# A change to a kernel

A Trainium2 kernel in raw Bass. Each change is traced through the code before it is run; then its result is given, and at the end why.

## The inputs

From the reference program:

~~~python
kernel_name = 'mk_seq_postln_d1_jaxref_r8_57fcf7'
~~~

The reference program's inputs, by name, type and shape:

~~~text
L0_attn_x: float32 [8, 1024, 128]
L0_attn_W_up: float32 [128, 512]
L0_attn_conv_w: float32 [4, 256]
L0_attn_conv_b: float32 [256]
L0_attn_Wq: float32 [64, 4, 4]
L0_attn_Wk: float32 [64, 4, 4]
L0_attn_Wv: float32 [64, 4, 4]
L0_attn_W_ig: float32 [768, 4]
L0_attn_b_ig: float32 [4]
L0_attn_W_fg: float32 [768, 4]
L0_attn_b_fg: float32 [4]
L0_attn_norm_w: float32 [256]
L0_attn_skip: float32 [256]
L0_attn_W_down: float32 [256, 128]
L0_ffn_gate_w: float32 [16, 128]
L0_ffn_ws_in: float32 [128, 128]
L0_ffn_vs_in: float32 [128, 128]
L0_ffn_ws_out: float32 [128, 128]
L0_ffn_e_win: float32 [16, 128, 64]
L0_ffn_e_vin: float32 [16, 128, 64]
L0_ffn_e_wout: float32 [16, 64, 128]
~~~

## The kernel

This version passes the check below. Parts that the changes do not touch are left out, as marked.

~~~python
from contextlib import ExitStack
import concourse.bass as bass
from concourse import mybir
F32 = mybir.dt.float32
F32R = mybir.dt.float32r
BF16 = mybir.dt.bfloat16
ALU = mybir.AluOpType
ACT = mybir.ActivationFunctionType
AX = mybir.AxisListType
P = 128
EPS_MIX = 1e-6
EPS_LN = 1e-5
NEG = -1e30
def mixer_moe_block(nc, x, W_up, conv_w, conv_b, Wq, Wk, Wv, W_ig, b_ig, W_fg, b_fg, norm_w, skip,
                    W_down, gate_w, ws_in, vs_in, ws_out, e_win, e_vin, e_wout, out):
    B, S, E = x.shape
    INNER = W_up.shape[1] // 2
    NH = b_ig.shape[0]
    DH = INNER // NH
    DV = DH + 1
    TAPS = conv_w.shape[0]
    HALO = TAPS - 1
    NP = INNER // P
# ... lines 24 to 26 left out
    G = 512
    NC = G // P
    HALVES = S // G
    NG = B * HALVES
    CS = S // P
    R = B * NH
# ... lines 33 to 35 left out
    assert E == P and INNER == 2 * P and DH == 64 and NH == 4 and HX == 64 and HALVES == 2
    x_g = x.rearrange("b (f k p) e -> (b f) p k e", f=HALVES, p=P)
    out_g = out.rearrange("b (f k p) e -> (b f) p k e", f=HALVES, p=P)
    xact_d = nc.dram_tensor("xact_scratch", [NG, P, 2 * NP * G], F32).ap()
    xt_d = nc.dram_tensor("xt_scratch", [NG, P, G], F32).ap()
    max_d = nc.dram_tensor("max_scratch", [NG, NH, G], F32).ap()
    inter_d = nc.dram_tensor("inter_scratch", [NG, NH, G], F32).ap()
    decay_d = nc.dram_tensor("decay_scratch", [NH, B, CS], F32).ap()
    with ExitStack() as ctx:
# ... lines 45 to 52 left out
        bank = [ctx.enter_context(nc.psum_tensor(f"bank{i}", [P, 512], F32)) for i in range(8)]
# ... lines 54 to 71 left out
        g_pad = sb("g_pad", [P, NP + 1, 2, 2 * R - NH])
        g_v = sb("g_v", [P, NP, 2 * NH])
        w_val = sb("w_val", [P, INNER])
        a_tok = sb("a_tok", [P, B, HALVES, NC, NH])
        w_tok = sb("w_tok", [P, B, HALVES, NC, NH])
# ... lines 77 to 101 left out
        vals = sb("vals", [P, NC, NH, DV])
        max_b = sb("max_b", [P, NH, G])
        D = sb("D", [P, 2, 2, 2, NP, P])
        C = sb("C", [P, 2, 2, NP, P])
        inter_w = sb("inter_w", [P, NP, G])
        keys = sb("keys", [P, 2, INNER])
        qs = sb("qs", [P, NP, G])
        state = sb("state", [P, NP, 2 * DV])
        kept = sb("kept", [P, NP, 2 * DV])
# ... lines 111 to 115 left out
        end_rows = sb("end_rows", [R, NC, 2, HALVES])
        carry_rows = sb("carry_rows", [R, CS + 1])
# ... lines 118 to 122 left out
        rows_decay = sb("rows_decay", [R, CS])
        end_max = sb("end_max", [R, CS])
# ... lines 125 to 130 left out
        u_sb = sb("u_sb", [P, NC, NH, DV])
        sq = sb("sq", [P, 2, NH, DH])
# ... lines 133 to 139 left out
        hn = sb("hn", [P, NC, INNER])
# ... lines 141 to 152 left out
        w_up = sb1("w_up", [P, 2 * INNER])
        qkv_block = sb1("qkv_block", [P, 3, NP, P])
        rows = sb1("rows", [8, INNER])
        v_center = sb1("v_center", [P, NP, P])
        w_up_t = sb1("w_up_t", [P, NP, P])
        up_hi = sb1("up_hi", [P, 2 * INNER], F32R)
        up_lo = sb1("up_lo", [P, 2 * INNER], F32R)
# ... lines 160 to 228 left out
        keytok_mm, keytok_out = sems("keytok_mm", 2), sems("keytok_out", 2)
        u_mm, u_out = sems("u_mm", NC), sems("u_out", NC)
        upd_mm, kept_done, state_done = sems("upd_mm", NC), sems("kept_done", NC), sems("state_done", NC)
# ... lines 232 to 242 left out
        logit_mm, ge_done = sem("logit_mm"), sem("ge_done")
        route = sem("route")
        combT_mm, combT_out = sem("combT_mm"), sem("combT_out")
        hin_mm, vin_mm = sem("hin_mm"), sem("vin_mm")
        silu_done, h1_done = sem("silu_done"), sem("h1_done")
        bc_mm, h2_done = sem("bc_mm"), sem("h2_done")
        o_mm = sem("o_mm")
        z2_done, st2_done, mv2_done, ve2_done = sem("z2_done"), sem("st2_done"), sem("mv2_done"), sem("ve2_done")
        rs2_done = sem("rs2_done")
        out_done = sem("out_done")
        def nth(g, per, i):
            return g * per + i + 1
        def alone(eng):
# ... lines 256 to 266 stand in the diff
        def back_bank(s, n):
            return (bank[1][:, 0:256], bank[1][:, 256:512], bank[2][:, 0:256])[n] if s else \
                (bank[0][:, 0:256], bank[2][:, 0:256], bank[1][:, 0:256])[n]
        def taps_by(b, n):
            if isinstance(b, int) and b >= EARLY:
                return EARLY * NP * TAPS + (b - EARLY) * NP * HALO + (n - 1 if n else 0) * NP
            return b * NP * TAPS + n * NP
        def late_half(h):
            return EARLY + h // HALVES, h % HALVES
        def batches(s):
            return slice(s * EARLY, (s + 1) * EARLY)
        def prev(eng, s, g, per=1):
            if isinstance(g, int) and g == 0:
                return
            eng.wait_ge(s, g * per)
        def prev2(eng, s, f):
            eng.wait_ge(s, f + 1)
        @block.sync
        def _(sp):
# ... lines 286 to 313 left out
            def phase1(b):
                first, last = isinstance(b, int) and b == 0, isinstance(b, int) and b == B - 1
                for f in range(HALVES):
# ... lines 317 to 325 left out
                    elif not first:
# ... lines 327 to 330 left out
            with sp.Fori(FFN_DMAS // HALVES, EARLY) as b:
# ... lines 332 to 350 left out
            def load_inter(g):
                for par in range(2):
                    sp.dma_start(inter_w[par * DH:(par + 1) * DH],
                                 inter_d[g].rearrange("(p two) t -> two p t", two=2)[par].partition_broadcast(DH)
# ... lines 355 to 359 left out
            def store_rows(dram, rows, s, f, part):
                by_chunk = dram.rearrange("(b f) h (k t) -> f k b h t", f=HALVES, k=NC)
                n = R // 2
                for k in range(NC):
                    r = k * R + part * n
                    sp.dma_start(by_chunk[f, k, batches(part)], rows[r:r + n, f]).then_inc(s, 16)
            def store_decay(part):
                n = R // 2
                sp.wait_ge(act_scan, part * ACT_SCAN + SCAN_DECAY_EXP)
                sp.dma_start(decay_d.rearrange("h b c -> b h c")[batches(part)], rows_decay[part * n:(part + 1) * n]
                             ).then_inc(decay_stored, 16)
            def load_decay(part):
                sp.wait_ge(decay_stored, 16 * (part + 1))
                c = slice(part * EARLY * CS, (part + 1) * EARLY * CS)
                for par in range(2):
                    for p in range(NP):
                        sp.dma_start(decay[par * DH:(par + 1) * DH, p, c],
                                     decay_d[2 * p + par, batches(part)].rearrange("b c -> (b c)").partition_broadcast(DH)
                                     ).then_inc(decay_in, 16)
            def store_maxima(part, f):
                sp.wait_ge(dve_scan, part * DVE_SCAN + SCAN_MAX)
                sp.wait_ge(act_scan, part * ACT_SCAN + SCAN_INTER)
                store_rows(max_d, run_max, max_stored, f, part)
                store_rows(inter_d, rows_inter, rows_stored, f, part)
# ... lines 384 to 387 left out
            sp.wait_ge(xact_stored[0], 16 * EARLY)
            load_xa(0)
            load_z(0)
            sp.dma_start(x_res[:], x_g[0]).then_inc(x_res_in, 16)
            store_xact(EARLY - 1, 1)
            late(1, False)
            store_decay(0)
            store_maxima(0, 1)
            load_decay(0)
            late_xact(1)
            late(2)
            store_maxima(0, 0)
            sp.wait_ge(xt_stored[1], 16 * EARLY)
# ... lines 401 to 407 stand in the diff
                        sp.wait_ge(xt_stored[i], 16 * B)
                        sp.wait_ge(xact_stored[i], 16 * B)
                sp.wait_ge(arg_sub, nth(g, 4, 3))
                if not (isinstance(g, int) and g == NG - 1):
                    load_max(g + 1)
                    if first:
                        late(3)
                    sp.wait_ge(val_mm[1], g + 1)
                    sp.dma_start(xT2[:], xt_d[g + 1]).then_inc(xT_in, 16)
                    sp.wait_ge(qs_done, g + 1)
                    load_inter(g + 1)
                    if first:
                        late(4)
                    elif isinstance(g, int) and g == 2:
                        store_decay(1)
                        store_maxima(1, 0)
                        store_maxima(1, 1)
                        load_decay(1)
                    sp.wait_ge(skip_done, nth(g, NP, NP - 1))
                    sp.wait_ge(score_mm[1][1], g + 1)
                    load_xa(g + 1)
                    if first:
                        late(5)
                        late(6)
                    for p in range(NP):
                        sp.wait_ge(hs_done[p], g + 1)
                    load_z(g + 1)
                    if first:
                        late(7)
                if f is not None:
                    store(f)
                if not (isinstance(g, int) and g == NG - 1):
                    sp.wait_ge(y1_done, g + 1)
                    sp.dma_start(x_res[:], x_g[g + 1]).then_inc(x_res_in, 16)
                if first:
                    late_xact(LATE)
# ... lines 444 to 449 left out
            groups(sp, mix, store, ready)
            sp.wait_ge(out_stored, 16 * NG)
        @block.gpsimd
        def _(pool):
            pool.memset(ident[:], 0.0).then_inc(pool_const, 1)
            pool.memset(block_mask[:], 1.0).then_inc(pool_const, 1)
            pool.memset(center[:], -1.0 / DH).then_inc(pool_const, 1)
# ... lines 457 to 465 left out
            pool.affine_select(out=center[:, 0:DH], in_=center[:, 0:DH], compare_op=ALU.is_ge, fill=0.0,
                               base=DH - 1, pattern=[[0, DH]], channel_multiplier=-1).then_inc(pool_const, 1)
            pool.affine_select(out=center[:, DH:P], in_=center[:, DH:P], compare_op=ALU.is_ge, fill=0.0,
                               base=-DH, pattern=[[0, DH]], channel_multiplier=1).then_inc(pool_const, 1)
# ... lines 470 to 472 left out
            pool.tensor_tensor(center[:], center[:], ident[:], ALU.add).then_inc(pool_const, 1)
# ... lines 474 to 476 left out
            for m in range(3):
                for s in range(NP):
                    i = pool.tensor_tensor(qkv_block[:, m, s].rearrange("p (b d) -> p b d", d=QD), mask,
                                           qkv_small[:, m, s].unsqueeze(1).to_broadcast([P, P // QD, QD]), ALU.mult)
            i.then_inc(blocks_made, 1)
            halves = pair_f[:].rearrange("r j (t m) -> r j t m", t=P // HX)
            for part in range(2):
                pool.affine_select(out=halves, in_=halves, compare_op=ALU.not_equal, fill=1.0, base=-NX * part,
                                   pattern=[[-2, NJ], [-1, 2], [0, HX]], channel_multiplier=1).then_inc(pool_const, 1)
                pool.wait_ge(pool_const, CONSTS + 1 + part)
# ... lines 487 to 493 left out
            pool.memset(vals[:, :, :, DH:DV], 1.0).then_inc(phase2_const, 1)
            masked = pool.to_reg(NEG)
            def args(g, kp):
                if kp == 0:
                    pool.wait_ge(max_in, 16 * (g + 1))
                a_g = a_tok[:].rearrange("p b f k h -> p (b f) k h")[:, bass.ds(g, 1)].rearrange("p g k h -> p (g k) h")
                for par in range(2):
                    prev(pool, C_done[kp][par], g)
                    pool.tensor_tensor(
                        D[:, kp, par],
                        a_g.rearrange("p k (s two) -> p two k s", two=2)[:, par, 2 * kp:2 * kp + 2]
                        .unsqueeze(3).to_broadcast([P, 2, NP, P]),
                        max_b[:].rearrange("p (s two) (k t) -> p two k s t", two=2, k=NC)[:, par, 2 * kp:2 * kp + 2],
                        ALU.subtract).then_inc(arg_sub, 1)
                for par in range(2):
                    pool.wait_ge(arg_sub, nth(g, 4, 2 * kp + par))
                    alone(pool)
                    d = D[:, kp, par].rearrange("p k s t -> p (k s) t")
                    pool.affine_select(out=d, in_=d, compare_op=ALU.is_ge, fill=masked, base=0,
                                       pattern=[[0, 2 * NP], [1, P]], channel_multiplier=-1).then_inc(arg_masked, 1)
            def power(dst, src, s):
                pool.tensor_tensor(dst, src, half[:, 0:NC], ALU.pow).then_inc(s, 1)
            def weigh_queries(g):
                pool.wait_ge(xa_in, 16 * (g + 1))
# ... lines 518 to 532 stand in the diff
                    if k < NP:
                        pool.tensor_scalar(mixed[:, k], xa[:, k], vecs[:, k, VS:VS + 1], None, ALU.mult
                                           ).then_inc(skip_done, 1)
                    if k in (1, 2) and not (isinstance(g, int) and g == NG - 1):
                        args(g + 1, k - 1)
                for kp in range(2):
                    c = slice(2 * kp, 2 * kp + 2)
                    pool.wait_ge(nrm_done[3], nth(g, 2, kp))
                    pool.tensor_tensor(r_h[:, c].rearrange("p k h -> p (k h)"), var_h[:, c].rearrange("p k h -> p (k h)"),
                                       half[:, 0:2 * NH], ALU.pow).then_inc(rh_done, 1)
                    pool.wait_ge(rh_done, nth(g, 2, kp))
                    pool.tensor_tensor(hn[:, c].rearrange("p k (h d) -> p (k h) d", d=DH),
                                       u_sb[:, c].rearrange("p k h d -> p (k h) d")[:, :, 0:DH],
                                       r_h[:, c].rearrange("p k h -> p (k h)").unsqueeze(2).to_broadcast([P, 2 * NH, DH]),
                                       ALU.mult).then_inc(hn_done, 1)
                if not (isinstance(g, int) and g == NG - 1):
                    weigh_queries(g + 1)
                pool.wait_ge(ve1_done, g + 1)
                power(rs1[:], ve1[:], rs1_done)
                if f is not None:
                    ffn(f)
# ... lines 554 to 556 left out
            pool.memset(state[:], 0.0).then_inc(phase2_const, 1)
# ... lines 558 to 569 left out
            groups(pool, mix, ffn, ready)
        @block.scalar
        def _(act):
# ... lines 573 to 590 left out
            def phase1(b):
                first = isinstance(b, int) and b == 0
                for f in range(HALVES):
                    if not first:
# ... lines 595 to 600 left out
                    if first:
# ... lines 602 to 608 left out
                    if f == 1:
                        phase1_xact(b, 0)
                        if first:
                            phase1_xt(1, 0)
                    elif not first:
# ... lines 614 to 617 left out
                    if not first:
# ... lines 619 to 622 left out
            def fold_parts():
                act.wait_ge(fold1_mm, 1)
                act.activation(w_key[:].rearrange("p s d -> p (s d)"), bank[5][:, 0:INNER], ACT.Copy, scale=DH ** -0.5)
                copy(v_center[:].rearrange("p s d -> p (s d)"), bank[5][:, INNER:])
                copy(w_up_t[:].rearrange("p s d -> p (s d)"), bank[6][:, 0:INNER])
                n8, small = 2 * NH * NP, bank[6][:, INNER:]
                copy(g_pad[:, 0:NP, :, R - NH:R], small[:, 0:n8].rearrange("p (s t h) -> p s t h", s=NP, t=2))
                copy(g_v[:].rearrange("p s d -> p (s d)"), small[:, n8:2 * n8])
                copy(w_gate[:], small[:, 2 * n8:2 * n8 + NX]).then_inc(fold1_out, 1)
            def fold_products():
                act.wait_ge(fold2_mm, 1)
                copy(w_val[:], bank[7][:, 0:INNER])
                copy(g_pad[:, NP, :, R - NH:R],
                     bank[7][:, INNER:INNER + 2 * NH].rearrange("p (t h) -> p t h", t=2)).then_inc(weights_ready, 1)
            def mix_front(g):
# ... lines 638 to 642 left out
                copy(vals[:, 0:2, :, 0:DH].rearrange("p k h d -> p (k h) d"),
                     bank[3][:].rearrange("p (q d) -> p q d", d=DH)).then_inc(val_out[0], 1)
            def decays(g):
                for q in range(4):
                    act.wait_ge(arg_masked, nth(g, 4, q))
                    d = D[:, q // 2, q % 2].rearrange("p k s t -> p (k s t)")
                    act.activation(d, d, ACT.Exp).then_inc(D_done, 1)
            def late_steps(k):
# ... lines 651 to 660 left out
                    late_z(4)
                elif k == 3:
                    late_xm(5)
                    late_xt(5)
                else:
                    late_xact(5)
                    late_z(5)
                    late_xm(6)
                    late_xt(6)
                    late_xact(6)
                    late_z(6)
                    late_xm(7)
                    late_xact(7)
# ... lines 674 to 680 stand in the diff
                        act.wait_ge(xact_stored[i], 16 * B)
                        act.wait_ge(xt_stored[i], 16 * B)
                if f is not None:
                    ffn_head(f)
                for j in range(NJ + 1):
                    if f is not None:
                        ffn_slot(f, j)
                    if second and j == SCAN_ENDS_SLOT:
                        scan_ends(1)
                    if j in U_SLOT:
                        k = U_SLOT[j]
                        if first:
                            late_steps(k)
                        act.wait_ge(u_mm[k], g + 1)
                        if k == 0:
                            prev(act, hn_done, g, 2)
                        copy(u_sb[:, k].rearrange("p h d -> p (h d)"), bank[3][:, 0:NH * DV]).then_inc(u_out[k], 1)
                        if k % 2:
                            c = slice(k - 1, k + 1)
                            act.wait_ge(u_out[k], g + 1)
                            if k == 1:
                                prev(act, ssq_done, g, 2)
                            else:
                                act.wait_ge(ssq_done, nth(g, 2, 0))
                            act.activation(sq[:].rearrange("p k h d -> p (k h) d"),
                                           u_sb[:, c].rearrange("p k h d -> p (k h) d")[:, :, 0:DH],
                                           ACT.Square).then_inc(sq_done, 1)
                last = isinstance(g, int) and g == NG - 1
                if first:
                    late_steps(NC)
                elif second:
                    scan_rows(1)
                if not last:
                    decays(g + 1)
                if not last:
                    mix_front(g + 1)
# ... lines 717 to 778 left out
            def scan_ends(s):
                act.wait_ge(ends_mm, s + 1)
                copy(end_rows[:].rearrange("r k t f -> r (k t f)"), ends_bank(s)[0:R, 0:NC * 2 * HALVES]).then_inc(act_scan, 1)
# ... lines 782 to 798 left out
            with act.Fori(1, EARLY) as b:
# ... lines 800 to 823 left out
            groups(act, mix, ffn, lambda: None)
        @block.vector
        def _(dve):
# ... lines 827 to 837 left out
            def tap(b, f, t):
                for p in range(NP):
                    a, src = acc[:, f, p], xm[:, f, p, t:t + G]
                    if t == 0:
# ... lines 842 to 846 left out
                        i = dve.tensor_scalar(a, src, vecs[:, p, 0:1], vecs[:, p, VB:VB + 1], ALU.mult, ALU.add)
                    else:
# ... lines 849 to 852 left out
                        i = dve.scalar_tensor_tensor(a, src, vecs[:, p, t:t + 1], a, ALU.mult, ALU.add)
# ... lines 854 to 874 left out
            with dve.Fori(1, EARLY) as b:
# ... lines 876 to 878 left out
            def scan_gates(s):
# ... lines 880 to 882 left out
                dve.tensor_scalar(flat_rows(min_f), bank[5][:, HALVES * P:], b_f[:], 0.0, ALU.add, ALU.min
                                  ).then_inc(dve_scan, 1)
                dve.tensor_scalar(flat_rows(pre_i), bank[5][:, 0:HALVES * P], b_i[:], None, ALU.add).then_inc(dve_scan, 1)
                if s == 0:
                    dve.memset(carry_rows[:, 0:1], NEG)
            def scan_chunks(s):
# ... lines 889 to 891 left out
                for f in range(HALVES):
                    i = dve.tensor_tensor_scan(lfc[:, f], min_f[:, f], log_f[:, f], 0.0, ALU.add, ALU.subtract)
# ... lines 894 to 903 left out
            def scan_carry(s):
# ... lines 905 to 909 left out
                for f in range(HALVES):
                    if f:
                        dve.wait_ge(dve_scan, d + 6 + f)
                    dve.tensor_tensor_scan(carry_rows[:, f * NC + 1:(f + 1) * NC + 1], by_chunk[:, 0, f], by_chunk[:, 1, f],
                                           carry_rows[:, f * NC:f * NC + 1], ALU.max, ALU.add).then_inc(dve_scan, 1)
# ... lines 915 to 920 left out
            def scan_maxima(s):
# ... lines 922 to 932 left out
                dve.tensor_scalar(neg_end[:], last_max, -1.0, None, ALU.mult).then_inc(dve_scan, 1)
                dve.tensor_tensor(flat_rows(rows_floor), flat_rows(lfc), flat_rows(run_max), ALU.add).then_inc(dve_scan, 1)
            def back(s, n):
                dve.wait_ge(back_mm, 2 * BACK if s else n + 1)
                d = (a_tok, w_tok, floor_tok)[n][:].rearrange("p b f k h -> p f k b h")
                rows = back_bank(s, n)[:, 0:CS * R].rearrange("p (f k b h) -> p f k b h", f=HALVES, k=NC, b=B)
                for f in range(HALVES):
                    if n == 2:
                        j = dve.tensor_scalar(d[:, f, :, batches(s)], rows[:, f, :, batches(s)], EPS_MIX, None, ALU.add)
# ... lines 942 to 960 left out
            dve.sem_inc(z2_done, 1)
            all_tok = lambda t: t[:].rearrange("p b f k h -> p (b f) (k h)")
            def of_group(t, g):
                return all_tok(t)[:, bass.ds(g, 1)].rearrange("p g (k h) -> p (g k) h", h=NH)
            def val_evac(g):
                dve.wait_ge(val_mm[1], g + 1)
                dve.tensor_copy(vals[:, 2:4, :, 0:DH].rearrange("p k h d -> p (k h) d"),
                                bank[0][:].rearrange("p (q d) -> p q d", d=DH)).then_inc(val_out[1], 1)
            def weigh_scores(g, kp):
                for par in range(2):
                    dve.wait_ge(D_done, nth(g, 4, 2 * kp + par))
                    dve.wait_ge(score_mm[kp][par], g + 1)
                    if kp:
                        dve.wait_ge(u_mm[1], g + 1)
# ... lines 975 to 993 stand in the diff
                dve.wait_ge(u_out[2 * kp + 1], g + 1)
                total = u_sb[:, c, :, DH]
                dve.scalar_tensor_tensor(nrm[:, c], total, -1.0, total, ALU.mult, ALU.max).then_inc(nrm_done[0], 1)
                dve.wait_ge(nrm_done[0], now)
                dve.scalar_tensor_tensor(nrm1[:, c], nrm[:, c], EPS_MIX, of_group(floor_tok, g)[:, c], ALU.add, ALU.max
                                         ).then_inc(nrm_done[1], 1)
                dve.wait_ge(nrm_done[1], now)
                dve.scalar_tensor_tensor(nrm2[:, c], nrm1[:, c], EPS_MIX, nrm1[:, c], ALU.mult, ALU.mult
                                         ).then_inc(nrm_done[2], 1)
                dve.wait_ge(sq_done, now)
                dve.tensor_reduce(ssq[:, c].rearrange("p k h -> p (k h)"), sq[:].rearrange("p k h d -> p (k h) d"),
                                  AX.X, ALU.add).then_inc(ssq_done, 1)
                dve.wait_ge(nrm_done[2], now)
                dve.wait_ge(ssq_done, now)
                dve.scalar_tensor_tensor(var_h[:, c], ssq[:, c], 1.0 / DH, nrm2[:, c], ALU.mult, ALU.add
                                         ).then_inc(nrm_done[3], 1)
            def gate_heads(g):
                dve.wait_ge(skip_done, nth(g, NP, NP - 1))
                dve.wait_ge(z_in, 16 * (g + 1))
                for p in range(NP):
                    dve.wait_ge(hnT_mm[p], g + 1)
                    dve.scalar_tensor_tensor(mixed[:, p], bank[1 + p][:], vecs[:, p, VN:VN + 1], mixed[:, p],
                                             ALU.mult, ALU.add).then_inc(mixed_done[p], 1)
                for p in range(NP):
                    dve.wait_ge(mixed_done[p], g + 1)
                    dve.tensor_tensor(mixed[:, p], mixed[:, p], silu_z[:, p], ALU.mult
                                      ).then_inc(hs_done[p], 1)
            flat = lambda t: t[:].rearrange("p k e -> p (k e)")
            def statistics(g, src, st, mv, ve, st_s, mv_s, ve_s):
# ... lines 1023 to 1031 left out
                dve.tensor_scalar(ve[:], mv[:, :, 1], EPS_LN, None, ALU.add).then_inc(ve_s, 1)
            def normalise(dst, src, mv, rs, s):
                for k in range(NC):
                    i = dve.tensor_scalar(dst[:, k], src[:, k], mv[:, k, 0:1], rs[:, k:k + 1], ALU.subtract, ALU.mult)
                i.then_inc(s, 1)
            def mixer_out(g):
                dve.wait_ge(down_mm, g + 1)
                dve.wait_ge(x_res_in, 16 * (g + 1))
                dve.tensor_tensor(flat(y1), bank[3][:], flat(x_res), ALU.add).then_inc(y1_done, 1)
                dve.wait_ge(y1_done, g + 1)
                statistics(g, y1, st1, mv1, ve1, st1_done, mv1_done, ve1_done)
            def mixer_norm(g):
                dve.wait_ge(rs1_done, g + 1)
                normalise(Y, y1, mv1, rs1, Y_done)
            def mix_front(g):
                val_evac(g)
                weigh_scores(g, 0)
            def scan_steps(g, j):
                if g == 1 and j == SCAN_CHUNKS_SLOT:
                    scan_chunks(1)
                elif g == 1 and j == SCAN_CARRY_SLOT:
                    scan_carry(1)
                elif g == 1 and j == SCAN_MAX_SLOT:
                    scan_maxima(1)
# ... lines 1056 to 1066 stand in the diff
                    if f is not None:
                        ffn_slot(f, j)
                    if isinstance(g, int):
                        scan_steps(g, j)
                    for what, arg in DVE_SLOT.get(j, ()):
                        if first:
                            late(LATE_STEPS.get((what, arg), 0))
                        if what == "route":
# ... lines 1075 to 1081 stand in the diff
                mixer_out(g)
                if first:
                    assert late_done[0] == LATE * TAPS, late_done[0]
                    scan_gates(1)
                if f is not None:
                    ffn_sum(f)
                mixer_norm(g)
                if not (isinstance(g, int) and g == NG - 1):
                    mix_front(g + 1)
                yT_low(g)
                if f is not None:
                    ffn_norm(f)
            def yT_low(f):
                dve.wait_ge(yT_hi_done, f + 1)
                dve.tensor_tensor(yT_lo[:], bank[7][:], yT_hi[:].bitcast(F32), ALU.subtract).then_inc(yT_lo_done, 1)
            def routing(f, part):
                def after(n):
                    dve.wait_ge(route, f * ROUTE + n)
                if part == 0:
                    dve.wait_ge(ge_done, f + 1)
                    dve.tensor_scalar(ge1[:], ge[:], 1.0, None, ALU.add).then_inc(route, 1)
                    after(1)
                    dve.reciprocal(gext[:, :, 0:NX], ge1[:]).then_inc(route, 1)
                elif part == 1:
# ... lines 1106 to 1117 left out
                elif part == 2:
# ... lines 1119 to 1121 left out
                    dve.tensor_reduce(csum[:], chosen[:], AX.X, ALU.add).then_inc(route, 1)
# ... lines 1123 to 1125 left out
                    dve.tensor_tensor(comb[:], chosen[:], crec[:].unsqueeze(2).to_broadcast([P, NC, NX]), ALU.mult
# ... lines 1127 to 1133 left out
            def ffn_slot(f, j):
                if j <= NJ:
# ... lines 1136 to 1140 left out
                    dve.tensor_tensor(dst[:, j % 2], s_in[:, j % 2], bank[5][:], ALU.mult).then_inc(h1_done, 1)
                if j >= 2:
                    dve.wait_ge(h1_done, nth(f, NJ + 1, j - 1))
                    dve.wait_ge(bc_mm, nth(f, NJ, j - 2))
                    dve.tensor_tensor(h2[:, (j - 1) % 2], h1[:, (j - 1) % 2], bank[6][:], ALU.mult).then_inc(h2_done, 1)
            def ffn_sum(f):
                dve.wait_ge(o_mm, f + 1)
                dve.tensor_tensor(flat(z2), bank[7][:], flat(Y), ALU.add).then_inc(z2_done, 1)
# ... lines 1149 to 1167 left out
            groups(dve, mix, ffn, lambda: None)
        @block.tensor
        def _(pe):
            pe.wait_ge(pool_const, IDENT)
            def fold_parts():
                pe.wait_ge(blocks_made, 1)
                pe.wait_ge(vec_out, 1)
                n8, small = 2 * NH * NP, bank[6][:, INNER:]
                for s in range(NP):
# ... lines 1177 to 1179 left out
                    pe.matmul(bank[5][:, INNER + s * P:INNER + (s + 1) * P], v, center[:], start=True, stop=True)
# ... lines 1181 to 1186 left out
            def fold_products():
# ... lines 1188 to 1190 left out
                for s in range(NP):
                    i = pe.matmul(bank[7][:, INNER:INNER + 2 * NH], w_up_t[:, s], g_v[:, s], start=(s == 0), stop=(s == NP - 1))
                i.then_inc(fold2_mm, 1)
            def gate_rows_of(b, f, group, data):
                for t in range(2):
                    for k in range(NC):
                        i = pe.matmul(bank[5][k * R:(k + 1) * R, (t * HALVES + f) * P:(t * HALVES + f + 1) * P],
                                      g_pad[:, group, t, R - NH * (b + 1):2 * R - NH * (b + 1)],
                                      data[:, k * P:(k + 1) * P], start=(b == f == t == 0 and group == NP),
                                      stop=(b in (EARLY - 1, B - 1)), skip_group_check=True)
# ... lines 1201 to 1259 left out
            def phase1(b):
                first = b == 0
                for f in range(HALVES):
                    if f == 0:
                        phase1_xt(b, 1)
                    elif not first:
# ... lines 1266 to 1269 left out
                    if first:
# ... lines 1271 to 1278 left out
                    if first and f == 1:
                        fold_products()
                    phase1_up(b, f, NP + 1)
                    if not first:
# ... lines 1283 to 1308 left out
            def mix_values(g):
                pe.wait_ge(xT_in, 16 * (g + 1))
                prev(pe, y1_done, g)
                prev(pe, state_done[NC - 1], g)
                for i in range(2):
                    for k in range(2):
                        c = 2 * i + k
                        ins = pe.matmul(bank[3 if i == 0 else 0][:, k * INNER:(k + 1) * INNER],
                                        xT2[:, c * P:(c + 1) * P], w_val[:], start=True, stop=True)
                    ins.then_inc(val_mm[i], 1)
                scores(g, 0)
            def scores(g, kp):
                for p in range(NP):
                    if kp == 0:
                        pe.wait_ge(key_out[p], g + 1)
                    else:
                        pe.wait_ge(C_done[0][p], g + 1)
                for k in range(2):
                    c = slice((2 * kp + k) * P, (2 * kp + k + 1) * P)
                    for p in range(NP):
                        for par in range(2):
                            r = slice(par * DH, (par + 1) * DH)
                            i = pe.matmul(bank[1 + par][:, (k * NP + p) * P:(k * NP + p + 1) * P],
# ... lines 1332 to 1345 stand in the diff
                    if isinstance(g, int) and g == 0:
                        pe.wait_ge(phase2_const, 5)
                    pe.wait_ge(qs_done, g + 1)
                    pe.wait_ge(val_out[1], g + 1)
                    prev(pe, state_done[NC - 1], g)
                else:
                    pe.wait_ge(state_done[k - 1], g + 1)
                for par in range(2):
                    pe.wait_ge(C_done[kp][par], g + 1)
# ... lines 1355 to 1365 stand in the diff
                                  vals[:, k, 2 * p:2 * p + 2].rearrange("p h d -> p (h d)"), start=True, stop=True)
                i.then_inc(upd_mm[k], 1)
            def head_transposes(g):
                pe.wait_ge(hn_done, nth(g, 2, 1))
                if isinstance(g, int) and g == 2:
                    pe.wait_ge(back_out, 2 * BACK)
                for p in range(NP):
                    pe.wait_ge(C_done[1][p], g + 1)
                    for k in range(NC):
                        i = pe.transpose(bank[1 + p][:, k * P:(k + 1) * P], hn[:, k, p * P:(p + 1) * P], ident[:])
                    i.then_inc(hnT_mm[p], 1)
            def down(g, half):
                if half == 0:
                    pe.wait_ge(u_out[NC - 1], g + 1)
# ... lines 1380 to 1422 left out
            def ffn_out(f, j):
# ... lines 1424 to 1428 left out
                for k in range(NC):
                    i = pe.matmul(bank[7][:, k * P:(k + 1) * P], h2[:, j % 2, k * P:(k + 1) * P], w,
                                  start=(j == k == 0), stop=(j == NJ), skip_group_check=True)
# ... lines 1432 to 1442 left out
            def late_steps(what, arg):
                if (what, arg) == ("C", 0):
                    late_first(4)
                elif (what, arg) == ("K", 1):
                    late_gates(4)
                    late_second(4)
                elif (what, arg) == ("C", 2):
                    late_first(5)
                    late_gates(5)
                elif (what, arg) == ("C", 3):
                    late_second(5)
                    late_first(6)
                    late_gates(6)
                    late_second(6)
                elif what == "H":
                    late_first(7)
                    late_gates(7)
                elif (what, arg) == ("D", 1):
                    late_second(7)
# ... lines 1462 to 1474 stand in the diff
                if f is not None:
                    ffn_logits(f)
                for j in range(NJ + 3):
                    if isinstance(g, int):
                        scan_steps(g, j)
# ... lines 1480 to 1486 stand in the diff
                if not (isinstance(g, int) and g == NG - 1):
                    mix_front(g + 1)
            def ffn(f):
                ffn_head(f)
                ffn_logits(f)
                for j in range(NJ + 3):
                    ffn_slot(f, j)
            def back(s, n):
                pe.wait_ge(act_scan, s * ACT_SCAN + SCAN_INTER + 1 + n) if n else pe.wait_ge(dve_scan, s * DVE_SCAN + 6)
                for f in range(HALVES):
                    i = pe.transpose(back_bank(s, n)[:, f * P:(f + 1) * P], (rows_a, rows_w, rows_floor)[n][:, f], ident[:])
                i.then_inc(back_mm, 1)
            def scan_ends(s):
                pe.wait_ge(dve_scan, s * DVE_SCAN + 6)
                for k in range(NC):
                    i = pe.matmul(ends_bank(s)[0:R, k * 2 * HALVES:(k + 1) * 2 * HALVES], ident[:, k * R:(k + 1) * R],
                                  ends[:].rearrange("p t f -> p (t f)"), start=(k == 0), stop=True, skip_group_check=True)
                i.then_inc(ends_mm, 1)
            def scan_carry(s):
# ... lines 1506 to 1508 left out
                for k in range(NC):
                    i = pe.matmul(ends_bank(s)[k * R:(k + 1) * R, NC * 2 * HALVES:NC * 2 * HALVES + HALVES],
                                  ident[0:R, 0:R], carried[:, k], start=True, stop=True, skip_group_check=True)
# ... lines 1512 to 1532 left out
            for h in range(NH):
                if h == NH - 1:
                    pe.wait_ge(back_out, 1)
                for k in range(NC):
                    i = pe.matmul(bank[(1, 2, 3, 0)[h]][:, k * P:(k + 1) * P],
                                  ident[:, k * R + h:k * R + h + 1].to_broadcast([P, P]), run_max[:, 0],
# ... lines 1539 to 1545 left out
            for p in range(NP):
                for k in range(NC):
                    for par in range(2):
                        r = k * R + 2 * p + par
                        i = pe.matmul(bank[(3, 0)[p]][par * DH:(par + 1) * DH, k * P:(k + 1) * P],
                                      ident[:, r:r + 1].to_broadcast([P, DH]), rows_inter[:, 0],
# ... lines 1552 to 1562 left out
            groups(pe, mix, ffn, lambda: None)
PE_SLOT = {0: (("C", 0),), 1: (("C", 1), ("S", 1), ("K", 1)), 2: (("C", 2),), 3: (("C", 3),),
           6: (("H", None),), 8: (("D", 0),), 9: (("D", 1),)}
DVE_SLOT = {0: (("route", 1), ("S", 0), ("route", 2)), 1: (("S", 1), ("route", 3), ("C", 1), ("K", 1)), 2: (("S", 2), ("R", 0)),
            3: (("S", 3),), 4: (("R", 1),), 6: (("H", None),)}
# ... lines 1568 to 1571 left out
LATE_STEPS = {("S", 0): 2, ("S", 1): 2, ("C", 1): 1, ("K", 1): 1, ("S", 2): 1, ("S", 3): 3, ("H", None): 4}
SCAN_GROUPS = 3
# ... lines 1574 to 1604 left out
~~~

## The check

Each version is built for the chip and then run in the instruction-level simulator with its race detector on. The run must end, and the outputs must be finite and agree with the reference within bounds. A version can fail by a data race, a semaphore race, a deadlock, NaN or inf, wrong values, a read of memory that it has not written, or a refusal by the build. The simulator fills memory that was never written with NaN and refuses most reads of bytes that still belong to an earlier tile. The race detector takes semaphore waits and drains, with what follows from them, as order. Queue order serves between TensorE's matmuls and transposes, except in the row-tile case below; on another engine it does not order a compute instruction's write after an earlier compute instruction's read, whatever the distance. It also counts as data races, when nothing orders them, two engines on one PSUM bank and 32-partition quadrant, reads included; two matmuls from different row tiles of one tiling mode into one bank and quadrant; and two Pool instructions in which different Q7 cores both read or both write the same 16 partitions, the cores being counted from each operand's start partition. A wait on an engine's compute instruction covers its earlier compute instructions. Most reads of SBUF or PSUM bytes last written under another tensor's name are refused, padding included.

## Change 1, to the kernel above

~~~diff
--- before.py
+++ after.py
@@ -256,11 +256,12 @@
             eng.sem_inc(waited, 1)
         def groups(eng, mix, ffn, ready):
             for g in range(SCAN_GROUPS):
-                mix(g, g - 1 if g else None)
+                mix(g, g - 1 if g else None, g % HALVES)
             ready()
-            with eng.Fori(SCAN_GROUPS, NG - 1) as g:
-                mix(g, g - 1)
-            mix(NG - 1, NG - 2)
+            with eng.Fori(SCAN_GROUPS, NG - 2, HALVES) as g:
+                mix(g, g - 1, 1)
+                mix(g + 1, g, 0)
+            mix(NG - 1, NG - 2, 1)
             ffn(NG - 1)
         def ends_bank(s):
             return bank[3][:, 260:] if s else bank[3][:, 0:252]
@@ -401,7 +402,7 @@
             sp.wait_ge(xact_stored[1], 16 * EARLY)
             sp.wait_ge(max_stored, 16 * HALVES * NC)
             sp.wait_ge(rows_stored, 16 * HALVES * NC)
-            def mix(g, f):
+            def mix(g, f, part):
                 first = isinstance(g, int) and g == 0
                 if isinstance(g, int) and g == 1:
                     for i in range(HALVES):
@@ -518,15 +519,18 @@
                 pool.wait_ge(inter_in, 32 * (g + 1))
                 prev(pool, u_mm[NC - 1], g)
                 pool.tensor_tensor(qs[:], xa[:], inter_w[:], ALU.mult).then_inc(qs_done, 1)
-            def mix(g, f):
+            def mix(g, f, part):
                 dec = decay[:].rearrange("p s (g k) -> p g k s", k=NC)[:, bass.ds(g, 1)].rearrange("p g k s -> p (g k) s")
                 for k in range(NC):
                     if k:
                         pool.wait_ge(state_done[k - 1], g + 1)
                     else:
                         prev(pool, state_done[NC - 1], g)
-                    pool.tensor_tensor(kept[:], state[:], dec[:, k, :].unsqueeze(2).to_broadcast([P, NP, 2 * DV]),
-                                       ALU.mult).then_inc(kept_done[k], 1)
+                    if (part, k) in ((0, 0), (1, NC - 1)):
+                        pool.sem_inc(kept_done[k], 1)
+                    else:
+                        pool.tensor_tensor(kept[:], state[:], dec[:, k, :].unsqueeze(2).to_broadcast([P, NP, 2 * DV]),
+                                           ALU.mult).then_inc(kept_done[k], 1)
                     if k == 0:
                         prev(pool, down_mm, g)
                         alone(pool)
@@ -674,7 +678,7 @@
                     late_z(7)
                     late_xact(8)
                     scan_gates(1)
-            def mix(g, f):
+            def mix(g, f, part):
                 first, second = (isinstance(g, int) and g == i for i in range(2))
                 if isinstance(f, int) and f == 0:
                     for i in range(HALVES):
@@ -975,19 +979,28 @@
                     dve.tensor_tensor(C[:, par].rearrange("p k s t -> p (k s t)"), bank[1 + par][:],
                                       D[:, kp, par].rearrange("p k s t -> p (k s t)"), ALU.mult
                                       ).then_inc(C_done[kp][par], 1)
-            def weigh_keys(g, kp):
+            def weigh_keys(g, kp, part):
                 dve.wait_ge(keytok_mm[kp], g + 1)
-                dve.tensor_tensor(keys[:].rearrange("p k (h d) -> p (k h) d", d=DH),
-                                  bank[0][:].rearrange("p (q d) -> p q d", d=DH),
-                                  of_group(w_tok, g)[:, 2 * kp:2 * kp + 2, :].rearrange("p k h -> p (k h)")
-                                  .unsqueeze(2).to_broadcast([P, 2 * NH, DH]), ALU.mult).then_inc(keytok_out[kp], 1)
-            def update_state(g, k):
+                n = 1 if kp and part else 2
+                dve.tensor_tensor(keys[:, 0:n].rearrange("p k (h d) -> p (k h) d", d=DH),
+                                  bank[0][:, 0:n * INNER].rearrange("p (q d) -> p q d", d=DH),
+                                  of_group(w_tok, g)[:, 2 * kp:2 * kp + n, :].rearrange("p k h -> p (k h)")
+                                  .unsqueeze(2).to_broadcast([P, n * NH, DH]), ALU.mult).then_inc(keytok_out[kp], 1)
+            def update_state(g, k, part):
+                if part and k == NC - 1:
+                    dve.wait_ge(u_mm[k], g + 1)
+                    dve.sem_inc(state_done[k], 1)
+                    return
                 dve.wait_ge(upd_mm[k], g + 1)
                 dve.wait_ge(kept_done[k], g + 1)
+                first = part == 0 and k == 0
                 new = bank[0][:, 0:NP * 2 * DV].rearrange("p (s d) -> p s d", s=NP)
                 for par in range(2):
                     r, c = slice(par * DH, (par + 1) * DH), slice(par * DV, (par + 1) * DV)
-                    i = dve.tensor_tensor(state[r, :, c], kept[r, :, c], new[r, :, c], ALU.add)
+                    if first:
+                        i = dve.tensor_copy(state[r, :, c], new[r, :, c])
+                    else:
+                        i = dve.tensor_tensor(state[r, :, c], kept[r, :, c], new[r, :, c], ALU.add)
                 i.then_inc(state_done[k], 1)
             def head_scale(g, kp):
                 c, now = slice(2 * kp, 2 * kp + 2), nth(g, 2, kp)
@@ -1056,11 +1069,11 @@
                 elif g == 2 and j == SCAN_BACK_SLOT:
                     for n in range(BACK):
                         back(1, n)
-            def mix(g, f):
+            def mix(g, f, part):
                 first = isinstance(g, int) and g == 0
                 if first:
                     late(1)
-                weigh_keys(g, 0)
+                weigh_keys(g, 0, part)
                 if f is not None:
                     routing(f, 0)
                 for j in range(NJ + 2):
@@ -1075,7 +1088,8 @@
                             if f is not None:
                                 routing(f, arg)
                         else:
-                            {"C": weigh_scores, "K": weigh_keys, "S": update_state, "R": head_scale}[what](g, arg) \
+                            {"C": weigh_scores, "K": lambda g, kp: weigh_keys(g, kp, part),
+                             "S": lambda g, k: update_state(g, k, part), "R": head_scale}[what](g, arg) \
                                 if arg is not None else gate_heads(g)
                 if first:
                     late(6)
@@ -1332,14 +1346,14 @@
                                           keyT[r, p, c], xa[r, p, c], start=True, stop=True)
                             if k and p:
                                 i.then_inc(score_mm[kp][par], 1)
-            def key_tokens(g, kp):
+            def key_tokens(g, kp, part):
                 pe.wait_ge(state_done[1] if kp else val_out[1], g + 1)
-                for k in range(2):
+                for k in range(1 if kp and part else 2):
                     for p in range(NP):
                         i = pe.transpose(bank[0][:, k * INNER + p * P:k * INNER + (p + 1) * P],
                                          keyT[:, p, (2 * kp + k) * P:(2 * kp + k + 1) * P], ident[:])
                 i.then_inc(keytok_mm[kp], 1)
-            def chunk(g, k):
+            def chunk(g, k, part):
                 kp, kk = k // 2, k % 2
                 pe.wait_ge(u_out[k - 1] if k else val_out[0], g + 1)
                 if k == 0:
@@ -1355,11 +1369,16 @@
                 c = slice(k * P, (k + 1) * P)
                 for p in range(NP):
                     o = bank[3][:, p * 2 * DV:(p + 1) * 2 * DV]
-                    pe.matmul(o, qs[:, p, c], state[:, p], start=True, stop=False, skip_group_check=True)
+                    new = part == 0 and k == 0
+                    if not new:
+                        pe.matmul(o, qs[:, p, c], state[:, p], start=True, stop=False, skip_group_check=True)
                     for par in range(2):
                         i = pe.matmul(o[:, par * DV:(par + 1) * DV], C[:, par, kk, p], vals[:, k, 2 * p + par],
-                                      start=False, stop=True, skip_group_check=True)
+                                      start=new, stop=True, skip_group_check=True)
                 i.then_inc(u_mm[k], 1)
+                if part and k == NC - 1:
+                    pe.sem_inc(upd_mm[k], 1)
+                    return
                 pe.wait_ge(state_done[k - 1] if kk else keytok_out[kp], g + 1)
                 for p in range(NP):
                     i = pe.matmul(bank[0][:, p * 2 * DV:(p + 1) * 2 * DV], keys[:, kk, p * P:(p + 1) * P],
@@ -1462,13 +1481,13 @@
                     phase1_gates(*late_half(6))
                     phase1_gates_x(*late_half(7))
                     phase1_gates(*late_half(7))
-            def mix(g, f):
+            def mix(g, f, part):
                 first = isinstance(g, int) and g == 0
                 if f is not None:
                     ffn_head(f)
                 if first:
                     late_first(3)
-                key_tokens(g, 0)
+                key_tokens(g, 0, part)
                 if first:
                     late_gates(3)
                     late_second(3)
@@ -1480,7 +1499,8 @@
                     if f is not None:
                         ffn_slot(f, j)
                     for what, arg in PE_SLOT.get(j, ()):
-                        {"S": scores, "K": key_tokens, "C": chunk, "D": down}[what](g, arg) \
+                        {"S": scores, "K": lambda g, kp: key_tokens(g, kp, part),
+                         "C": lambda g, k: chunk(g, k, part), "D": down}[what](g, arg) \
                             if arg is not None else head_transposes(g)
                         if first:
                             late_steps(what, arg)
~~~

### Trace

1. The diff hunk by hunk.
- `groups`: passes `part` (0 or 1) to every `mix`. The loop becomes `Fori(SCAN_GROUPS, NG - 2, HALVES)` with two bodies.
- SP and ACT: only the signature of `mix`.
- Pool: for (part, k) of (0,0) and (1,3) the write of `kept` becomes `sem_inc(kept_done[k], 1)`.
- DVE `weigh_keys`: one chunk of `keys` and bank 0 for kp=1, part 1. `update_state`: at (1,3) it waits on `u_mm[3]` and does a bare `sem_inc(state_done[3])`. At (0,0) it copies bank 0 into `state`.
- PE `key_tokens`: one chunk at kp=1, part 1. `chunk`: at (0,0) no `qs`/`state` product, and `start=new`. At (1,3) a bare `sem_inc(upd_mm[3])` with no update product.
- The dispatch dictionaries gain lambdas.

2. Group coverage. `late_half` starts at EARLY and the late work reaches batch 7, so B=8 and NG=16 fit the printed code. Static groups 0, 1, 2 get parts 0, 1, 0. The loop takes g=3, 5, 7, 9, 11, 13 and runs g with part 1 and g+1 with part 0, which covers 3 to 14. Group 15 gets part 1. `x_g` orders groups as `(b f)`, so even means the first half. The f arguments run g-1, then g: every group is lagged once, and `ffn(15)` ends it. The `isinstance` guards keep g+1 away from integer tests. The signature of `Fori` with a step is not printed, nor how many registers the doubled set of expressions such as `nth(f, NJ + 1, j - 1)` takes. That is an unseen point, not a finding.

3. Do the values stay right? `carry_rows` has one row per batch and head, and column 0 is NEG (-1e30). The decay and inter weights of a batch's chunk 0 come from an Exp of something near -1e30, so both are 0. The old `qs @ state` and `kept` terms there were zero. Copying `new` gives the same state. After chunk 3 of part 1 the state only meets that zero decay, so its update is dead. The values agree.

4. Off-diagonal blocks of `state`. The product `qs[:, p, c]` with `state[:, p]` reads all 130 columns on 128 partitions, while `update_state` writes only `[r, :, c]`. The rest must be zero, and comes from `pool.memset(state[:], 0.0)`. At g=0, is the first DVE write ordered after that memset, now that `kept_done[0]` comes from a sequencer instruction? PE in chunk 0 has `pe.wait_ge(phase2_const, 5)`, the wait that the old PE read of `state` in that chunk needed. DVE then waits `upd_mm[0]`, a later matmul's completion. Ordered.

5. PSUM bits in chunk (0,0). For p=0, par 0 writes bank 3 columns 0:65 with start and par 1 writes 65:130 with start; p=1 writes 130:195 and 195:260. Each start clears bits of the whole bank, not data, as the Trainium skill's page "PSUM — Partial Sum Buffer" says. No later product accumulates on these columns, so nothing is lost. In other chunks `new` is false and each p still runs start, then two additions, back to back. The scan pieces in `bank[3][:, 260:]` run between chunks, not inside one.

6. Shapes. At n=1: `keys[:, 0:1]` gives [P,4,64], `bank[0][:, 0:256]` gives [P,4,64], and the weights broadcast as [P,4,64]. `w_tok` slice 2:3 is chunk 2. PE transposes chunk 2 only (k=0), and chunk 2 reads `keys[:, 0]`. `keys[:, 1]` would be read by chunk 3, which returns first. The copy has [64,2,65] on both sides, PSUM to SBUF on DVE, one input. Legal.

7. A bare increment says nothing about the completion of compute that its engine has neither waited for nor drained, so who relied on `state_done[3]` at odd g? Take g=3, then 4.
- PE `mix_values(4)` writes banks 3 and 0. The last DVE reader of bank 0 is `update_state(3, 2)`. Chunk 3 waited on `state_done[2]`, attached to the add. Closed without `state_done[3]`. Bank 3 is covered by `prev(pe, y1_done, g)`, and y1 comes after slot 3 on DVE.
- PE chunk 0 of group 4 no longer reads `state`.
- Pool at group 4, k=0 no longer touches `kept` or `state`. Its write of `mixed[:, 0]` waits on `down_mm`.
- Even groups keep the real increment, so odd group 5's read of `state` in chunk 0 and Pool's write of `kept` are covered.

8. `kept` across a batch edge. Pool writes it last at (3, k=2), and DVE reads it in update 2. The next write is (4, k=1), after `state_done[0] >= 5`, attached to the DVE copy, which covers earlier DVE reads. At (5, k=0) Pool waits on the real `state_done[3] >= 5`. Ordered.

9. `state` writes and reads. DVE's copy in group 4 must follow the PE read in chunk 3 of group 3. It waits on `upd_mm[0] >= 5`, a later matmul. Pool's last read of `state`, at (3, k=2), was met by `kept_done[2]`. Nothing is open.

10. Did DVE lean on `kept_done` as cover for earlier Pool reads, such as `var_h` before `head_scale` rewrites it? `("R", 0)` follows `("S", 1)` in DVE_SLOT, and `kept_done[1]` is attached to a real instruction in both parts. Pool's reads in group g-1 precede it. `("R", 1)` comes later still.

11. Could a bare increment overtake a real one? `upd_mm[3]`: the real one of group 2 takes it to 3, and DVE waits for 3 before `state_done[3]` reaches 3. PE waits for that before chunk 0 of group 3, so its bare increment (to 4) is later. `state_done[3]`: DVE's bare increment in group 3 follows `u_mm[3] >= 4`, which follows PE's wait for 3. `kept_done[0]`: Pool's bare one in group 4 follows `state_done[3] >= 4`, reached after DVE waited for `kept_done[0] >= 4`. `kept_done[3]`: Pool's bare one in group 3 follows `state_done[0] >= 4`, and DVE met `kept_done[3] >= 3` in group 2. Every later wait needs a count that includes the bare one.

12. Deadlock. At (1,3) DVE waits on `u_mm[3]`, which PE raises before the old `upd_mm[3]`; the wait is weaker. At g=0 Pool raises `kept_done[0]` at once. All counts that the change touches still rise by one per group: `keytok_mm[1]` is attached to the last transpose also with one chunk. No wait is starved.

13. WAR on `keys`. `weigh_keys(4, 0)` writes both chunks after `keytok_mm[0] >= 5`, a PE instruction behind chunk 2's update product. `C` is rewritten after `score_mm[0]` of the next group, also behind chunk 3. `vals[:, 2:4]` is rewritten after `val_mm[1]`. Ordered.

14. Weighing. No fault was found. The riskiest access is PE's write of bank 0 in `mix_values` after a part 1 group, since `state_done[3]` is then a bare increment; chunk 3's `pe.wait_ge(state_done[k - 1], g + 1)` closes it. What remains is the unseen builder side of the stepped, doubled loop. The forecast is a pass.

Verdict before the run: it passes the check (chance of passing: 83 in 100).

### Result

The version passed the check. It also gave the right result on a Trainium2 chip.

## Why change 1 passed

A near version deadlocked:

~~~text
DeadlockException: Deadlock detected!
simulate(): machine quiescent with 42 timeline(s) still parked — deadlock:
  core 0 I-1443: parked on SemWait { wait: SyncWait { sync_type: semaphore, id: 237, ant_name: Some("hin_mm"), wait_mode: sem_ge_imm, wait_value: Some(16), wait_reg: None }, receive_overhead_ns: 4 }
  core 0 I-2466: parked on SemWait { wait: SyncWait { sync_type: semaphore, id: 198, ant_name: Some("upd_mm_3"), wait_mode: sem_ge_imm, wait_value: Some(3), wait_reg: None }, receive_overhead_ns: 11 }
[cut]
~~~

From that version to this one:

~~~diff
--- before.py
+++ after.py
@@ -1378,4 +1378,5 @@
                 i.then_inc(u_mm[k], 1)
                 if part and k == NC - 1:
+                    pe.sem_inc(upd_mm[k], 1)
                     return
                 pe.wait_ge(state_done[k - 1] if kk else keytok_out[kp], g + 1)
~~~

With `part` 1 the last chunk of the batch feeds nothing, so its update product is dropped. `upd_mm[3]` must still rise once per group, because `update_state` waits with `dve.wait_ge(upd_mm[k], g + 1)`. In `chunk`, `pe.sem_inc(upd_mm[k], 1)` before the `return` keeps that count.

Without that line only even groups raise it: group 0 makes 1, group 1 adds nothing, group 2 makes 2, and DVE in group 2 needs 3. The near run shows this wait: I-2466 is parked on `upd_mm_3` with `wait_value: Some(3)`. The `hin_mm` wait for 16 is likely a follower. The message names neither engine.

A bare increment does not report completion of compute that its engine has neither waited for nor drained, but nothing leans on it for that here. DVE's dead-update branch waits on `u_mm[3]` before it raises `state_done[3]`. PE's later write of bank 0 is covered by chunk 3's `pe.wait_ge(state_done[k - 1], g + 1)`, met by the real chunk 2 update. The rule that decides the case comes from the code: each wait for `g + 1` counts one increment per group.

The trace in hindsight. The forecast was right. Steps 11 and 12 decide it: step 11 takes `upd_mm[3]` to 3 in group 2 and to 4 by the bare increment in group 3, and step 12 finds that every count that the change touches rises by one per group. Both recount correctly. 

Step 3's zero weights rest in part on left-out scan lines, and step 2 left open the stepped, doubled `Fori`. The result settles both: the version builds and its values agree in the simulator and on the chip.

To carry over. When work is skipped in only some iterations but waits count `g + 1`, recount each semaphore through a skipped iteration and the next real one. Then check that no reader took the bare increment for completion of the dropped work.
